# A change to a kernel

A Trainium2 kernel in raw Bass. Each change is traced through the code before it is run; then its result is given, and at the end why.

## The inputs

From the reference program:

~~~python
kernel_name = 'mk_adj_seq_d1_adj_r2_26f61b'
~~~

The reference program's inputs, by name, type and shape:

~~~text
x: float32 [4096, 256]
adj: int32 [4096, 4096]
L0_gnn_Wq: float32 [256, 256]
L0_gnn_bq: float32 [256]
L0_gnn_Wk: float32 [256, 256]
L0_gnn_bk: float32 [256]
L0_gnn_Wv: float32 [256, 256]
L0_gnn_bv: float32 [256]
L0_gnn_Wo: float32 [256, 256]
L0_gnn_bo: float32 [256]
L0_gnn_W1: float32 [1024, 256]
L0_gnn_b1: float32 [1024]
L0_gnn_W2: float32 [256, 1024]
L0_gnn_b2: float32 [256]
L0_gnn_ln1_g: float32 [256]
L0_gnn_ln1_b: float32 [256]
L0_gnn_ln2_g: float32 [256]
L0_gnn_ln2_b: float32 [256]
~~~

## The kernel

This version passes the check below. Parts that the changes do not touch are left out, as marked.

~~~python
from contextlib import ExitStack
import concourse.bass as bass
from concourse import mybir
ALU = mybir.AluOpType
ACT = mybir.ActivationFunctionType
F32 = mybir.dt.float32
I32 = mybir.dt.int32
U32 = mybir.dt.uint32
AX_X = mybir.AxisListType.X
P = 128
N = 4096
D = 256
# ... lines 13 to 16 left out
TILES = N // P
GROUP = 4
GROUPS = TILES // GROUP
KC = D // P
# ... lines 21 to 24 left out
BANK = 512
BANKS = 8
FOUND = 8
EDGES = [[0, 27, 94, 203, 353, 543, 774, 1047, 1360, 1713, 2108, 2544, 3020, 3537, N],
         [0, 448, 1792, N], [0, 448, 1792, N], [0, 1024, N]] + [[0, 1024, N]] * 4 + [[0, N]] * (TILES - 8)
ROOM = [16] + [8] * (TILES - 1)
CHUNKS = [1] + [2] * 7 + [3] * 4 + [2] * (TILES - 12)
NSEG = [len(e) - 1 for e in EDGES]
# ... lines 33 to 40 stand in the diff
        out.append(out[-1] + v)
    return out
KV_AT = [0, NCH[0], 0, NCH[2]] + [NCH[2] + NCH[3], NCH[0], 0, NCH[2]] * (TILES // GROUP - 1)
# ... lines 44 to 46 left out
class At:
# ... lines 48 to 50 left out
        self.g0 = g0 + j // GROUP
        self.rep = GROUP * self.g0 + self.j
        self.par = self.rep % 2
# ... lines 54 to 67 left out
    def next(self):
        return At(self.g, self.j + 1, self.g0)
def build(nc, x, xT, adj, wqkvT, bq, bk, bqkv, woT, bo, w1T, b1, w2T, b2, g1, be1, g2, be2, out):
    with ExitStack() as ctx:
        def sb(name, shape, dt=F32):
            return ctx.enter_context(nc.sbuf_tensor(name, shape, dt))
        def sem(name):
            return ctx.enter_context(nc.semaphore(name))
        def flat(ap):
            return ap.rearrange("p a b -> p (a b)")
        ps = ctx.enter_context(nc.psum_tensor("ps", [P, BANKS, BANK], F32))
        QE, SMALL, ELL, POST, ME, ACC = 0, 2, 3, 4, 6, 7
# ... lines 80 to 83 left out
        bias_qkv = sb("bias_qkv", [P, 3 * D])
# ... lines 85 to 87 left out
        rows = {n: sb("row_" + n, [P, D]) for n in ("bo", "b2", "g1", "be1", "g2", "be2")}
        ident = sb("ident", [P, P])
        not_ident = sb("not_ident", [P, P])
        before = sb("before", [P, P])
# ... lines 92 to 100 left out
        q_all = sb("q_all", [P, TILES, D])
        kv_dram = nc.dram_tensor("kv_table", (N, 2 * D), F32, kind="Internal").ap()
        kv_self = [sb(f"kv_self{i}", [P, 2 * D]) for i in range(2)]
        WORDS = FOUND + 2
        adj_buf = [sb(f"adj_buf{i}", [P, N + FOUND], I32) for i in range(2)]
# ... lines 106 to 124 left out
        kv_slots = sb("kv_slots", [P, NCH[0] + NCH[1], 2 * D])
# ... lines 126 to 137 left out
        s_const = sem("s_const")
# ... lines 139 to 144 left out
        s_qkv_ps = sem("s_qkv_ps")
        s_qkv_raw = sem("s_qkv_raw")
        s_qkv = sem("s_qkv")
        s_kv_out = [sem("s_kv_out0"), sem("s_kv_out1")]
# ... lines 149 to 164 left out
        onehot_ready = sem("onehot_ready")
# ... lines 166 to 182 left out
        acc_ps = sem("acc_ps")
        recip_ready = sem("recip_ready")
        ctx_ready = sem("ctx_ready")
# ... lines 186 to 193 stand in the diff
            "ffT": [P, FC, GROUP * P], "stats": [P, GROUP, 6], "mv": [P, GROUP, 2], "rstd": [P, GROUP], "spare": [P, 1],
        }
        x_h1 = sb("post_x_h1", [P, 2, GROUP, D])
# ... lines 197 to 204 stand in the diff
        lots = words + NCH[0] * P
        picked_of = [ff_flat[:, lots:lots + NCH[0] * ROOM[0]], picked[:]]
        absent_of = [ff_flat[:, lots + NCH[0] * ROOM[0]:lots + 2 * NCH[0] * ROOM[0]], absent[:]]
        onehot_of = [x_h1[:].rearrange("p a b c -> p (a b c)")[:, 0:NCH[0] * P].rearrange("p (c n) -> p c n", n=P),
                     onehot[0][:], onehot[1][:]]
        gKT = q_all[:].rearrange("p t d -> p (t d)").rearrange("p (k n) -> p k n", k=KC)
# ... lines 211 to 218 stand in the diff
        gV = g_small[:, KC * P + 8 * P:KC * P + 8 * P + TILES * DK].rearrange("p (t d) -> p t d", d=DK)
        gstat = sb("gstat", [P, 4])
        gpost = {"g": 1, **{n: (v[:, 0:1] if n in ("ctx", "x", "h1", "stats", "mv", "rstd") else v) for n, v in views.items()},
                 **post_signals("g_")}
        gpost["ctxT"] = post_buffers["ctxT"][:, :, 0:P]
        gpost["ffT"] = post_buffers["ffT"][:, :, 0:P]
# ... lines 225 to 229 left out
        CONSTS = 18
# ... lines 231 to 235 left out
        def wait(eng, s, value):
            if not isinstance(value, int) or value > 0:
                eng.wait_ge(s, value)
# ... lines 239 to 243 left out
        def lists(q, u):
            if q.rep == 0:
                return first_idx[:, u, :]
            at = unit_range(q) + u - NSEG[0]
            return flat(idx_all[:, bass.ds(at, 1), :]) if not isinstance(at, int) else idx_all[:, at, :]
        def kv(q):
# ... lines 250 to 262 stand in the diff
            for u in reversed(range(q.nseg)):
                lo, hi = cols[u], cols[u + 1]
                part = a[:, lo:hi + FOUND]
# ... lines 266 to 288 left out
        def count_act(act, q):
            act.wait_ge(diag_clear, q.t + 1)
            wait(act, counted, q.t)
            for u in range(q.nseg):
                lo, hi = EDGES[q.rep][u], EDGES[q.rep][u + 1]
                last = nc.scalar.activation(counted_out[:, lo:hi], adj_buf[q.par][:, lo:hi], ACT.Copy,
                                            accum_out=per_unit(counts, q, u))
            last.then_inc(counted, 1)
# ... lines 297 to 301 left out
        def starts_over(dve, g, g0):
            dve.wait_ge(counted, (g + 1) * GROUP)
            if g0 == 0:
                n0 = NSEG[0]
                nc.vector.tensor_scalar(over[:, 0:n0], counts[:, 0:n0], float(ROOM[0]), None, ALU.is_gt)
                n = U_AT[GROUP]
                nc.vector.tensor_scalar(over[:, n0:n], counts[:, n0:n], float(FOUND), None, ALU.is_gt).then_inc(over_ready, 1)
            else:
                c, n = units_of(counts, g, g0)
                nc.vector.tensor_scalar(units_of(over, g, g0)[0], c, float(FOUND), None, ALU.is_gt).then_inc(over_ready, 1)
        def starts_pe(pe, g, g0):
            c, n = units_of(counts, g, g0)
            pe.wait_ge(over_ready, g + 1)
            wait(pe, starts_ready, g)
            if isinstance(g, int):
                pe.wait_ge(counted, (g + 1) * GROUP)
            nc.tensor.matmul(ps[:, SMALL, 0:n], before[:], c, start=True, stop=True)
            nc.tensor.matmul(ps[:, SMALL, n:2 * n], all_ones[:], c, start=True, stop=True)
            nc.tensor.matmul(ps[:, SMALL, 2 * n:3 * n], all_ones[:], units_of(over, g, g0)[0], start=True, stop=True).then_inc(starts_ps, 1)
        def starts_dve(dve, g, g0):
# ... lines 322 to 324 left out
            nc.vector.tensor_scalar(mid, c, -0.5, 0.5, ALU.mult, ALU.add).then_inc(starts_link, 1)
# ... lines 326 to 335 left out
            else:
                there = bass.ds(at - NSEG[0], n) if not isinstance(at, int) else slice(at - NSEG[0], at - NSEG[0] + n)
                here = bass.ds(at, n) if not isinstance(at, int) else slice(at, at + n)
                nc.vector.tensor_copy(idx_all[:, there, FOUND], small[:, 0:n])
                nc.vector.tensor_tensor(bad[:, 0, here], small[:, n:2 * n], holds[:, here], ALU.is_gt)
# ... lines 341 to 348 stand in the diff
                last = nc.scalar.activation(flat(rt_of[buf(q)])[:, u * w:(u + 1) * w], edge_no[:, 0:w], ACT.Abs,
                                            bias=per_unit(neg_mid, q, u))
            last.then_inc(distance, 1)
        def rt_dve(dve, q):
            dve.wait_ge(distance, q.t + 1)
            for u in range(q.nseg):
                w = q.per * P
                part = flat(rt_of[buf(q)])[:, u * w:(u + 1) * w]
                last = nc.vector.tensor_scalar(part, part, per_unit(half, q, u), None, ALU.is_le)
            last.then_inc(rt_ready, 1)
        def lists_pe(pe, q, prefixes):
            pe.wait_ge(rt_ready, q.t + 1)
            pe.wait_ge(starts_ready, prefixes)
            wait(pe, onehot_ready, q.t)
            w = q.room + 2
            for c in range(q.nch):
                last = nc.tensor.matmul(ps[:, SMALL, c * w:(c + 1) * w], rt_of[buf(q)][:, c, :], lists(q, c // q.per),
                                        start=True, stop=True)
            last.then_inc(lists_ps, 1)
        def hot(q):
            return slot_hot[q.par][:, 0:q.nch * q.room].rearrange("p (c k) -> p c k", k=q.room)
        def cols_dve(dve, q):
            w = q.room + 2
            at = ps[:, SMALL, 0:q.nch * w].rearrange("p (c w) -> p c w", w=w)
            dve.wait_ge(lists_ps, q.t + 1)
            slots = slot_of[q.par][:, 0:q.nch]
            nc.vector.tensor_tensor(slots.rearrange("p (u c) -> p u c", c=q.per),
                                    edge_col[:, 0:q.per].unsqueeze(1).to_broadcast([P, q.nseg, q.per]),
                                    at[:, :, q.room].rearrange("p (u c) -> p u c", c=q.per), ALU.subtract).then_inc(slots_ready, 1)
            nc.vector.tensor_copy(row_of[q.par][:, 0:q.nch], at[:, :, q.room + 1])
            dve.wait_ge(slots_ready, q.t + 1)
            nc.vector.tensor_tensor(hot(q), slot_no[:, 0:q.room].unsqueeze(1).to_broadcast([P, q.nch, q.room]),
                                    slots.unsqueeze(2).to_broadcast([P, q.nch, q.room]), ALU.is_equal).then_inc(hot_ready, 1)
            dve.wait_ge(hot_ready, q.t + 1)
            wait(dve, cols_ready, q.t)
            pick = picked_of[1 if q.rep else 0][:, 0:q.nch * q.room].rearrange("p (c k) -> p c k", k=q.room)
            nc.vector.tensor_tensor(pick, hot(q), at[:, :, 0:q.room], ALU.mult).then_inc(picked_ready, 1)
            dve.wait_ge(picked_ready, q.t + 1)
            with nc.allow_low_precision(reason="one whole number below 4096 and zeros"):
                nc.vector.tensor_reduce(col_of[q.par][:, 0:q.nch], pick, AX_X, ALU.add).then_inc(cols_ready, 1)
        def onehot_dve(dve, q):
            wait(dve, acc_ps, q.t - 1)
            for c in range(q.nch):
                last = nc.vector.tensor_scalar(onehot_of[buf(q)][:, c, :], row_1[:], row_of[q.par][:, c:c + 1], None, ALU.is_equal)
            last.then_inc(onehot_ready, 1)
        def gather_pool(pool, q):
# ... lines 395 to 397 left out
            else:
                wait(pool, acc_ps, q.t - 3)
# ... lines 400 to 405 left out
        def self_load(act, q):
            wait(act, acc_ps, q.t - 1)
            rows_at = bass.ds(q.t * P, P) if not isinstance(q.t, int) else slice(q.t * P, (q.t + 1) * P)
# ... lines 409 to 422 left out
        def scores_dve(dve, q):
            dve.wait_ge(gathered[q.par], (q.total(G_AT) + q.nch) * 16)
            for bank, c0, n, place, number in fills(q):
                dve.wait_ge(qe_ps, number + 1)
                wait(dve, scores_ready, number if place == 0 else number - 1)
                nc.vector.tensor_tensor(product[place % 2][:, 0:n, :], ps[:, bank, 0:n * D].rearrange("p (c d) -> p c d", d=D),
                                        kv(q)[:, c0:c0 + n, 0:D], ALU.mult).then_inc(product_ready, 1)
                dve.wait_ge(product_ready, number + 1)
                if c0 == 0:
                    wait(dve, below_ready, q.t - 1)
                nc.vector.tensor_reduce(s_e[q.par][:, c0:c0 + n, :].rearrange("p c h -> p (c h)"),
                                        product[place % 2][:, 0:n, :].rearrange("p c (h d) -> p (c h) d", d=DK), AX_X, ALU.add
                                        ).then_inc(scores_ready, 1)
# ... lines 436 to 448 left out
        def ell_pe(pe, q):
# ... lines 450 to 452 left out
            for u in range(q.nseg):
                for c in range(q.per):
                    k = u * q.per + c
                    bank, off = ELL + u * w // BANK, u * w % BANK
# ... lines 457 to 517 left out
        def post_store(sp, q, n, t):
            sp.wait_ge(q["final"], n + 1)
            sp.dma_start(out_rows[:, bass.ds(t, q["g"]), :] if not isinstance(t, int) else out_rows[:, t:t + q["g"], :], q["h1"]
                         ).then_inc(q["stored"], 16)
# ... lines 522 to 531 left out
        def post_pe_attn(pe, q, n, bank):
# ... lines 533 to 537 left out
            last.then_inc(q["attn_ps"], 1)
        def post_pe_h1(pe, q, n, bank):
            pe.wait_ge(q["h1_done"], n + 1)
            transposed(pe, q["h1"], q["g"], bank, q["h1T_ps"])
        def post_pe_ff(pe, q, n, bank, fs):
            for f in fs:
                if f == 0:
                    pe.wait_ge(q["h1T"], n + 1)
                if f >= 2:
                    pe.wait_ge(q["ff"], n * FC + f - 1)
                for k in range(KC):
                    last = nc.tensor.matmul(ps[:, bank + f % 2, 0:q["g"] * P], w1[:, k, f * P:(f + 1) * P], q["ctxT"][:, k, :],
                                            start=(k == 0), stop=(k == KC - 1))
                last.then_inc(q["ff_ps"], 1)
        def post_pe_out(pe, q, n, bank, js):
            for j in js:
                if j == 0:
                    pe.wait_ge(q["ff"], (n + 1) * FC)
# ... lines 556 to 558 left out
                if j == q["g"] - 1:
                    last.then_inc(q["out_ps"], 1)
        def post_act_copy(act, q, n, bank, ready, done):
            w = KC * q["g"] * P
            act.wait_ge(q[ready], n + 1)
            src = flat(ps[:, bank:bank + (w + BANK - 1) // BANK, :])[:, 0:w]
            nc.scalar.copy(q["ctxT"], src.rearrange("p (k n) -> p k n", k=KC)).then_inc(q[done], 1)
        def post_act_ff(act, q, n, bank, fs):
            for f in fs:
                act.wait_ge(q["ff_ps"], n * FC + f + 1)
                nc.scalar.activation(q["ffT"][:, f, :], ps[:, bank + f % 2, 0:q["g"] * P], ACT.Relu,
                                     bias=bias_1T[:, f:f + 1]).then_inc(q["ff"], 1)
        def post_dve_sum(dve, q, n, bank, k):
# ... lines 572 to 574 left out
            ps_ready, other, add, res, mv_done = ((q["attn_ps"], q["x_biased"], q["x"], q["res1"], q["mv1"]) if k == 0 else
# ... lines 576 to 578 left out
            if k == 0:
                wait(dve, q["stored"], n * 16)
            nc.vector.tensor_tensor(flat(q["h1"]), src, flat(add), ALU.add).then_inc(res, 1)
            dve.wait_ge(res, n + 1)
            for j in range(g):
                last = nc.vector.bn_stats(q["stats"][:, j, :], q["h1"][:, j, :])
            last.then_inc(q["link"], 1)
            dve.wait_ge(q["link"], n * 2 + 1 + k)
            nc.vector.memset(q["spare"], 0.0)
            for j in range(g):
                last = nc.vector.bn_aggr(q["mv"][:, j, :], q["stats"][:, j, :])
# ... lines 590 to 599 stand in the diff
            pool.wait_ge(q["x_loaded"], (n + 1) * 16)
            nc.gpsimd.tensor_tensor(q["x"], q["x"], wide("bo", q["g"]), ALU.add).then_inc(q["x_biased"], 1)
        def post_pool_rstd(pool, q, n, k):
# ... lines 603 to 616 stand in the diff
        def general_sync(sp):
            with sp.Fori(0, GROUPS) as c:
                sp.wait_ge(s_gkt, c * KC)
                sp.dma_start(gXT, xT_cols[:, :, bass.ds(c * GROUP * P, GROUP * P)]).then_inc(s_gx, 16)
            with sp.Fori(0, TILES) as t:
                sp.wait_ge(s_gqt_ps, t)
                sp.dma_start(gx, xT_cols[:, :, bass.ds(t * P, P)]).then_inc(s_gxq, 16)
                sp.wait_ge(s_gmask, t)
                sp.dma_start(gadj, adj[bass.ds(t * P, P), :]).then_inc(s_gadj, 16)
                for h in range(HEADS):
                    sp.wait_ge(s_gpv, t * HEADS + h)
                    sp.dma_start(gV, kv_dram.rearrange("(t p) d -> p t d", p=P)[:, :, D + h * DK:D + (h + 1) * DK]).then_inc(s_gv, 16)
                post_load(sp, gpost, t, t)
                post_store(sp, gpost, t, t)
            sp.wait_ge(gpost["stored"], TILES * 16)
        def general_pool(pool):
# ... lines 633 to 642 stand in the diff
                    act.wait_ge(s_gkt_ps, c * KC + part + 1)
                    nc.scalar.activation(gKT[:, part, bass.ds(c * GROUP * P, GROUP * P)], ps[:, part, :], ACT.Identity,
                                         bias=bias_kT[:, part:part + 1]).then_inc(s_gkt, 1)
            with act.Fori(0, TILES) as t:
# ... lines 647 to 651 left out
                for h in range(HEADS):
# ... lines 653 to 656 left out
                    for part in range(PT_PARTS):
                        act.wait_ge(s_gpt_ps, n * PT_PARTS + part + 1)
                        nc.scalar.copy(gPT, flat(ps[:, 0:PT_TILES * P // BANK, :])).then_inc(s_gpt, 1)
# ... lines 660 to 662 left out
        def general_pe(pe):
            with pe.Fori(0, GROUPS) as c:
                pe.wait_ge(s_gx, (c + 1) * 16)
                pe.wait_ge(s_gkt, c * KC)
# ... lines 667 to 671 left out
            pe.wait_ge(s_gkt, GROUPS * KC)
            with pe.Fori(0, TILES) as t:
                pe.wait_ge(gpost["res2"], t)
# ... lines 675 to 708 left out
        def general_dve(dve):
            with dve.Fori(0, TILES) as t:
                dve.wait_ge(s_gadj, (t + 1) * 16)
                nc.vector.tensor_tensor(gadj[:, bass.ds(t * P, P)], gadj[:, bass.ds(t * P, P)], ident[:], ALU.add).then_inc(s_gdiag, 1)
                dve.wait_ge(s_gdiag, t + 1)
                nc.vector.tensor_scalar(gmask, gadj, 0.0, NEG, ALU.is_equal, ALU.mult).then_inc(s_gmask, 1)
                dve.wait_ge(s_gmask, t + 1)
                for h in range(HEADS):
                    n = t * HEADS + h
                    dve.wait_ge(s_gscores, n + 1)
                    nc.vector.tensor_tensor(gS, flat(ps[:]), gmask, ALU.add).then_inc(s_gmasked, 1)
# ... lines 720 to 722 left out
                    nc.vector.tensor_scalar(gstat[:, 1:2], gstat[:, 0:1], -SCALE, None, ALU.mult).then_inc(s_gnm, 1)
# ... lines 724 to 727 left out
                    nc.vector.tensor_scalar(gpost["ctx"][:, 0, h * DK:(h + 1) * DK], ps[:, BANKS - 1, 0:DK], gstat[:, 3:4], None,
                                            ALU.mult).then_inc(s_gctx, 1)
# ... lines 730 to 733 left out
        def general(eng, path):
            eng.wait_ge(flag_ready, 1)
            eng.wait_ge(post["stored"], GROUPS * 16)
            raised = eng.value_load(flag[0:1, 0:1], min_val=0, max_val=1)
            with eng.If(raised > 0):
# ... lines 739 to 748 stand in the diff
        def _(sp):
            def load_adj(q):
                wait(sp, extracted, q.t - 1)
                wait(sp, counted, q.t - 1)
                rows_at = bass.ds(q.t * P, P) if not isinstance(q.t, int) else slice(q.t * P, (q.t + 1) * P)
                sp.dma_start(adj_buf[q.par][:, 0:N], adj[rows_at, :]).then_inc(adj_loaded[q.par], 16)
            load_adj(At(0, 0, 0))
            for c in range(2):
                sp.dma_start(xbuf[:, c], xT_cols[:, :, c * GROUP * P:(c + 1) * GROUP * P]).then_inc(s_x[c], 16)
# ... lines 758 to 764 left out
        def _(pool):
            for t, v in ((ident, 0.0), (neg_half, -0.5), (eps_col, EPS), (not_ident, 1.0), (before, 1.0), (all_ones, 1.0),
                         (ones8, 1)):
                nc.gpsimd.memset(t[:], v).then_inc(s_const, 1)
            for b in adj_buf:
                nc.gpsimd.memset(b[:, N:N + FOUND], 1).then_inc(s_const, 1)
            pool.wait_ge(s_const, 9)
            diagonal = [[-1, P]]
            nc.gpsimd.affine_select(out=ident[:], in_=ident[:], compare_op=ALU.not_equal, fill=1.0, base=0,
                                    pattern=diagonal, channel_multiplier=1).then_inc(s_const, 1)
            nc.gpsimd.affine_select(out=not_ident[:], in_=not_ident[:], compare_op=ALU.not_equal, fill=0.0, base=0,
                                    pattern=diagonal, channel_multiplier=1).then_inc(s_const, 1)
            nc.gpsimd.affine_select(out=before[:], in_=before[:], compare_op=ALU.is_gt, fill=0.0, base=0,
                                    pattern=[[1, P]], channel_multiplier=-1).then_inc(s_const, 1)
            exact = {"allow_small_or_imprecise_dtypes": True}
            nc.gpsimd.iota(row_1[:], [[1, P]], base=1, channel_multiplier=0, **exact).then_inc(s_const, 1)
            nc.gpsimd.iota(edge_no[:], [[1, 3 * P]], base=0, channel_multiplier=0, **exact).then_inc(s_const, 1)
            nc.gpsimd.iota(edge_col[:], [[P, 3]], base=0, channel_multiplier=1, **exact).then_inc(s_const, 1)
            nc.gpsimd.iota(slot_no[:], [[1, max(ROOM)]], base=0, channel_multiplier=0, **exact).then_inc(s_const, 1)
            nc.gpsimd.iota(first_idx[:, :, ROOM[0] + 1], [[0, NSEG[0]]], base=1, channel_multiplier=1, **exact).then_inc(s_const, 1)
            nc.gpsimd.iota(idx_all[:, :, FOUND + 1], [[0, UNITS - NSEG[0]]], base=1, channel_multiplier=1, **exact).then_inc(s_const, 1)
            u = 0
            while u < UNITS:
                t = [i for i in range(TILES) if U_AT[i] <= u < U_AT[i + 1]][0]
                end = t
                while end < TILES and CHUNKS[end] == CHUNKS[t]:
                    end += 1
# ... lines 792 to 817 stand in the diff
                n = g - 1
                for j in range(GROUP):
                    q = At(g, j, g0)
                    if q.rep + 2 < TILES:
                        gather_pool(pool, q.next().next())
                    if j == 0 and g0 > 1:
# ... lines 824 to 847 stand in the diff
        def _(act):
            for dst, src in ((wqkv, wqkvT.rearrange("(k p) n -> p k n", p=P)), (bias_qkv, bqkv.to_broadcast([P, 3 * D]))):
                act.dma_start(dst[:], src).then_inc(s_first_weights, 16)
            count_act(act, At(0, 0, 0))
            for dst, src in ((wo, woT.rearrange("(k p) n -> p k n", p=P)),
                             (w1, w1T.rearrange("(k p) n -> p k n", p=P)), (w2, w2T.rearrange("(k p) n -> p k n", p=P)),
                             (bias_qT, bq), (bias_kT, bk), (bias_1T, b1)):
# ... lines 855 to 886 stand in the diff
                    q = At(g, j, g0)
# ... lines 888 to 906 stand in the diff
                        post_load(act, post, g, g * GROUP)
            loops(act, group)
            n = GROUPS - 1
            post_act_copy(act, post, n, POST, "ctxT_ps", "ctxT_done")
            post_act_copy(act, post, n, POST, "h1T_ps", "h1T")
            post_act_ff(act, post, n, POST, range(FC))
            general(act, general_act)
        @block.tensor
        def _(pe):
# ... lines 916 to 922 stand in the diff
                    for r in range(GROUP):
                        bank = 6 * (r % 2)
                        wait(pe, s_qkv_raw, (i * 2 + half_no) * GROUP + r - 1)
                        for at, cols in ((bank, slice(D, 3 * D)), (bank + 1, slice(0, D))):
                            for k in range(KC):
                                last = nc.tensor.matmul(ps[:, at, 0:cols.stop - cols.start], xbuf[:, half_no, k, r * P:(r + 1) * P],
# ... lines 929 to 945 stand in the diff
            def group(g, g0):
                n = g - 1
# ... lines 948 to 959 stand in the diff
                        post_pe_ctx(pe, post, n, POST, ctx_ready, g * GROUP)
# ... lines 961 to 972 stand in the diff
                        me_pe(pe, q.next())
                    if q.rep + 2 < TILES and FILLS[q.rep + 2] > 2:
# ... lines 975 to 986 stand in the diff
            post_pe_attn(pe, post, n, POST)
            post_pe_h1(pe, post, n, POST)
            post_pe_ff(pe, post, n, POST, range(FC))
            post_pe_out(pe, post, n, POST, range(GROUP))
            general(pe, general_pe)
        @block.vector
        def _(dve):
            dve.wait_ge(s_const, CONSTS)
            dve.wait_ge(s_holds, HOLDS)
# ... lines 996 to 1036 stand in the diff
                    if g0 > 1 and j == 0:
                        post_dve_sum(dve, post, n - 1, POST, 1)
                    if later and j == 1:
# ... lines 1040 to 1046 stand in the diff
                    if later and j == 1:
                        post_dve_norm(dve, post, n, 0)
# ... lines 1049 to 1057 stand in the diff
                    post_dve_sum(dve, post, n, POST, k)
                    post_dve_norm(dve, post, n, k)
            nc.vector.tensor_reduce(flag_f[:], flat(bad[:]), AX_X, ALU.max).then_inc(flag_link, 1)
# ... lines 1061 to 1094 left out
~~~

## The check

Each version is built for the chip and then run in the instruction-level simulator with its race detector on. The run must end, and the outputs must be finite and agree with the reference within bounds. A version can fail by a data race, a semaphore race, a deadlock, NaN or inf, wrong values, a read of memory that it has not written, or a refusal by the build. The simulator fills memory that was never written with NaN and refuses most reads of bytes that still belong to an earlier tile.

## Change 1, to the kernel above

~~~diff
--- before.py
+++ after.py
@@ -33,8 +33,9 @@
 NCH = [NSEG[t] * CHUNKS[t] for t in range(TILES)]
 FILLS = [(c + 1) // 2 for c in NCH]
 UNITS = sum(NSEG)
-AHEAD = 16
-LAG = 2
+AHEAD = 12
+LAG = 9
+COUNTING = GROUPS - AHEAD // GROUP
 def running(values):
     out = [0]
     for v in values:
@@ -186,8 +187,8 @@
         flag_link = sem("flag_link")
         flag_ready = sem("flag_ready")
         def post_signals(name):
-            signals = ("x_loaded x_biased ctxT_ps ctxT_done attn_ps res1 mv1 rstd1 norm1 h1_done h1T_ps h1T "
-                       "ff_ps ff h1_b2 out_ps res2 mv2 rstd2 norm2 final stored link plink").split()
+            signals = ("x_loaded x_biased ctxT_ps ctxT_done attn_ps res1 mv1 rstd1 norm h1_done h1T_ps h1T "
+                       "ff_ps ff h1_b2 out_ps res2 mv2 rstd2 final stored link plink").split()
             return {n: sem(name + n) for n in signals}
         post_shapes = {
             "ctx": [P, GROUP, D], "ctxT": [P, KC, GROUP * P], "x": [P, GROUP, D], "h1": [P, GROUP, D],
@@ -197,8 +198,8 @@
         post_buffers = {n: sb("post_" + n, s) for n, s in post_shapes.items() if n not in ("x", "h1")}
         views = {**{n: b[:] for n, b in post_buffers.items()}, "x": x_h1[:, 0], "h1": x_h1[:, 1]}
         post = {"g": GROUP, **views, **post_signals("p_")}
+        xbuf = flat(kv_slots[:, 12:16, :]).rearrange("p (b k n) -> p b k n", b=2, k=KC)
         ff_flat = flat(post_buffers["ffT"][:])
-        xbuf = ff_flat[:, 0:2 * KC * GROUP * P].rearrange("p (b k n) -> p b k n", b=2, k=KC)
         words = NCH[0] * ROOM[0] * HEADS
         spread_of = [ff_flat[:, 0:words], spread[:]]
         rt_of = [ff_flat[:, words:words + NCH[0] * P].rearrange("p (c n) -> p c n", n=P), rt[0][:], rt[1][:]]
@@ -211,8 +212,9 @@
         gmask = flat(kv_slots[:])[:, 0:N]
         gS = adj_buf[1][:, 0:N].bitcast(F32)
         gadj = adj_buf[0][:, 0:N]
-        gXT = xbuf[:, 0]
-        gx = xbuf[:, 1, :, 0:P]
+        g_xbuf = ff_flat[:, 0:2 * KC * GROUP * P].rearrange("p (b k n) -> p b k n", b=2, k=KC)
+        gXT = g_xbuf[:, 0]
+        gx = g_xbuf[:, 1, :, 0:P]
         g_small = flat(kv_slots[:])[:, N:]
         gQT = g_small[:, 0:KC * P].rearrange("p (k n) -> p k n", k=KC)
         gPT = g_small[:, KC * P:KC * P + 8 * P]
@@ -250,13 +252,15 @@
             return kv_slots[:, KV_AT[q.rep]:KV_AT[q.rep] + q.nch, :]
         def buf(q):
             return 0 if q.rep == 0 else 1 + q.par
-        def extract_dve(dve, q, n):
+        def clear_dve(dve, q):
             a = adj_buf[q.par]
-            cols = EDGES[q.rep]
             dve.wait_ge(adj_loaded[q.par], (q.g * 2 + q.j // 2 + 1) * 16)
             diag = a[:, bass.ds(q.t * P, P)] if not isinstance(q.t, int) else a[:, q.t * P:(q.t + 1) * P]
             wait(dve, extracted, q.t)
             nc.vector.tensor_tensor(diag, diag, not_ident[:], ALU.mult).then_inc(diag_clear, 1)
+        def extract_dve(dve, q, n):
+            a = adj_buf[q.par]
+            cols = EDGES[q.rep]
             dve.wait_ge(diag_clear, q.t + 1)
             if not isinstance(q.t, int):
                 nc.vector.memset(spare_dve[:, q.j:q.j + 1], 0.0)
@@ -341,8 +345,6 @@
                 nc.vector.tensor_copy(bad[:, 1, here], small[:, 2 * n:3 * n]).then_inc(starts_ready, 1)
         def distance_act(act, q):
             wait(act, me_ps, q.t - 1)
-            if q.rep == 0:
-                act.wait_ge(s_qkv_ps, TILES)
             act.wait_ge(starts_ready, q.g + 1)
             for u in range(q.nseg):
                 w = q.per * P
@@ -590,10 +592,16 @@
             last.then_inc(mv_done, 1)
         def post_dve_norm(dve, q, n, k):
             dve.wait_ge(q["rstd2" if k else "rstd1"], n + 1)
+            scale, shift = (rows["g2"], rows["be2"]) if k else (rows["g1"], rows["be1"])
             for j in range(q["g"]):
-                last = nc.vector.tensor_scalar(q["h1"][:, j, :], q["h1"][:, j, :], q["mv"][:, j, 0:1], q["rstd"][:, j:j + 1],
-                                               ALU.subtract, ALU.mult)
-            last.then_inc(q["norm2" if k else "norm1"], 1)
+                h = q["h1"][:, j, :]
+                last = nc.vector.scalar_tensor_tensor(h, h, q["mv"][:, j, 0:1], scale[:], ALU.subtract, ALU.mult)
+            last.then_inc(q["norm"], 1)
+            dve.wait_ge(q["norm"], n * 2 + 1 + k)
+            for j in range(q["g"]):
+                h = q["h1"][:, j, :]
+                last = nc.vector.scalar_tensor_tensor(h, h, q["rstd"][:, j:j + 1], shift[:], ALU.mult, ALU.add)
+            last.then_inc(q["final" if k else "h1_done"], 1)
         def wide(name, g):
             return rows[name][:].unsqueeze(1).to_broadcast([P, g, D])
         def post_pool_bias(pool, q, n):
@@ -603,14 +611,8 @@
             g = q["g"]
             pool.wait_ge(q["mv2" if k else "mv1"], n + 1)
             nc.gpsimd.tensor_tensor(q["rstd"], q["mv"][:, :, 1], eps_col[:, 0:g], ALU.add).then_inc(q["plink"], 1)
-            pool.wait_ge(q["plink"], n * 4 + 2 * k + 1)
+            pool.wait_ge(q["plink"], n * 2 + k + 1)
             nc.gpsimd.tensor_tensor(q["rstd"], q["rstd"], neg_half[:, 0:g], ALU.pow).then_inc(q["rstd2" if k else "rstd1"], 1)
-        def post_pool_affine(pool, q, n, k):
-            g = q["g"]
-            pool.wait_ge(q["norm2" if k else "norm1"], n + 1)
-            nc.gpsimd.tensor_tensor(q["h1"], q["h1"], wide("g2" if k else "g1", g), ALU.mult).then_inc(q["plink"], 1)
-            pool.wait_ge(q["plink"], n * 4 + 2 * k + 2)
-            nc.gpsimd.tensor_tensor(q["h1"], q["h1"], wide("be2" if k else "be1", g), ALU.add).then_inc(q["final" if k else "h1_done"], 1)
         def post_pool_b2(pool, q, n):
             pool.wait_ge(q["h1T_ps"], n + 1)
             nc.gpsimd.tensor_tensor(q["h1"], q["h1"], wide("b2", q["g"]), ALU.add).then_inc(q["h1_b2"], 1)
@@ -633,10 +635,8 @@
             with pool.Fori(0, TILES) as t:
                 post_pool_bias(pool, gpost, t)
                 post_pool_rstd(pool, gpost, t, 0)
-                post_pool_affine(pool, gpost, t, 0)
                 post_pool_b2(pool, gpost, t)
                 post_pool_rstd(pool, gpost, t, 1)
-                post_pool_affine(pool, gpost, t, 1)
         def general_act(act):
             with act.Fori(0, GROUPS) as c:
                 for part in range(KC):
@@ -739,10 +739,12 @@
                 path(eng)
             eng.wait_ge(flag_ready, 1)
         def loops(eng, group):
-            for g in range(4):
+            for g in range(3):
                 group(g, g)
-            with eng.Fori(4, GROUPS - 1) as g:
-                group(g, 4)
+            with eng.Fori(3, COUNTING) as g:
+                group(g, 3)
+            with eng.Fori(COUNTING, GROUPS - 1) as g:
+                group(g, COUNTING)
             group(GROUPS - 1, GROUPS - 1)
         block = ctx.enter_context(nc.Block())
         @block.sync
@@ -792,26 +794,29 @@
                 nc.gpsimd.memset(holds[:, u:U_AT[end]], float(CHUNKS[t] * P)).then_inc(s_holds, 1)
                 u = U_AT[end]
             pool.wait_ge(s_first_weights, 2 * 16)
-            def add_biases(t, par):
-                pool.wait_ge(s_qkv_raw, t + 1)
-                q_at = q_all[:, bass.ds(t, 1), :] if not isinstance(t, int) else q_all[:, t:t + 1, :]
-                nc.gpsimd.tensor_tensor(q_at, q_at, bias_qkv[:, 0:D].unsqueeze(1), ALU.add)
-                nc.gpsimd.tensor_tensor(kv_self[par][:], kv_self[par][:], bias_qkv[:, D:3 * D], ALU.add).then_inc(s_qkv, 1)
-                pool.wait_ge(s_qkv, t + 1)
-                rows_at = bass.ds(t * P, P) if not isinstance(t, int) else slice(t * P, (t + 1) * P)
-                pool.dma_start(kv_dram[rows_at, :], kv_self[par][:]).then_inc(s_kv_out[par], 16)
+            kv_groups = kv_dram.rearrange("(t p) d -> p t d", p=P)
             def project_pair(i, last):
                 for half_no in range(2):
+                    first = (i * 2 + half_no) * GROUP
                     for r in range(GROUP):
-                        add_biases((i * 2 + half_no) * GROUP + r, r % 2)
+                        t = first + r
+                        pool.wait_ge(s_qkv_raw, t + 1)
+                        q_at = q_all[:, bass.ds(t, 1), :] if not isinstance(t, int) else q_all[:, t:t + 1, :]
+                        nc.gpsimd.tensor_tensor(q_at, q_at, bias_qkv[:, 0:D].unsqueeze(1), ALU.add)
+                        kv_at = kv_slots[:, half_no * GROUP + r, :]
+                        nc.gpsimd.tensor_tensor(kv_at, kv_at, bias_qkv[:, D:3 * D], ALU.add).then_inc(s_qkv, 1)
                     if not last:
-                        cols = ((i + 1) * 2 + half_no) * GROUP * P
+                        cols = first * P + 2 * GROUP * P
                         pool.dma_start(xbuf[:, half_no], xT_cols[:, :, bass.ds(cols, GROUP * P)]).then_inc(s_x_later[half_no], 16)
+                    pool.wait_ge(s_qkv, first + GROUP)
+                    there = bass.ds(first, GROUP) if not isinstance(first, int) else slice(first, first + GROUP)
+                    pool.dma_start(kv_groups[:, there, :], kv_slots[:, half_no * GROUP:(half_no + 1) * GROUP, :]
+                                   ).then_inc(s_kv_out[half_no], 16)
             with pool.Fori(0, GROUPS // 2 - 1) as i:
                 project_pair(i, False)
             project_pair(GROUPS // 2 - 1, True)
-            for par in range(2):
-                pool.wait_ge(s_kv_out[par], TILES // 2 * 16)
+            for half_no in range(2):
+                pool.wait_ge(s_kv_out[half_no], GROUPS // 2 * 16)
             gather_pool(pool, At(0, 0, 0))
             gather_pool(pool, At(0, 1, 0))
             def group(g, g0):
@@ -824,24 +829,19 @@
                         post_pool_rstd(pool, post, n - 1, 1)
                     if j == 1 and g0 > 0:
                         post_pool_rstd(pool, post, n, 0)
-                    if j == 0 and g0 > 1:
-                        post_pool_affine(pool, post, n - 1, 1)
-                        post_store(pool, post, n - 1, (n - 1) * GROUP)
                     if j == 0 and g0 > 0:
                         post_pool_bias(pool, post, n)
-                    if j == 1 and g0 > 0:
-                        post_pool_affine(pool, post, n, 0)
+                    if j == 0 and g0 > 1:
+                        post_store(pool, post, n - 1, (n - 1) * GROUP)
                     if j == 2 and g0 > 0:
                         post_pool_b2(pool, post, n)
             loops(pool, group)
+            post_pool_bias(pool, post, GROUPS - 1)
             for n in (GROUPS - 2, GROUPS - 1):
                 if n == GROUPS - 1:
-                    post_pool_bias(pool, post, n)
                     post_pool_rstd(pool, post, n, 0)
-                    post_pool_affine(pool, post, n, 0)
                     post_pool_b2(pool, post, n)
                 post_pool_rstd(pool, post, n, 1)
-                post_pool_affine(pool, post, n, 1)
                 post_store(pool, post, n, n * GROUP)
             general(pool, general_pool)
         @block.scalar
@@ -855,32 +855,25 @@
                 act.dma_start(dst[:], src).then_inc(s_weights, 16)
             for name, src in (("bo", bo), ("b2", b2), ("g1", g1), ("be1", be1), ("g2", g2), ("be2", be2)):
                 act.dma_start(rows[name][:], src.to_broadcast([P, D])).then_inc(s_weights, 16)
-            def take(t, par, i):
+            def take(t):
+                c = t // GROUP
                 act.wait_ge(s_qkv_ps, t + 1)
-                wait(act, s_kv_out[par], i * 16)
-                nc.scalar.copy(kv_self[par][:], ps[:, 6 * par, :])
-                q_at = q_all[:, bass.ds(t, 1), :] if not isinstance(t, int) else q_all[:, t:t + 1, :]
-                nc.scalar.copy(q_at, ps[:, 6 * par + 1:6 * par + 2, 0:D]).then_inc(s_qkv_raw, 1)
-            for i in range(LAG):
-                take(2 * i, 0, i)
-                take(2 * i + 1, 1, i)
-            def take_and_count(g, g0):
-                for j in range(GROUP):
-                    i = g * GROUP + j + LAG
-                    if GROUP * g0 + j + LAG < TILES // 2:
-                        take(i * 2, 0, i)
-                        take(i * 2 + 1, 1, i)
-                    if GROUP * g0 + j > 0:
-                        count_act(act, At(g, j, g0))
-            take_and_count(0, 0)
-            take_and_count(1, 1)
-            take_and_count(2, 2)
-            take_and_count(3, 3)
-            for par in range(2):
-                act.wait_ge(s_kv_out[par], TILES // 2 * 16)
+                wait(act, s_kv_out[c % 2], c // 2 * 16)
+                bank = 6 * (t % 2)
+                nc.scalar.copy(kv_slots[:, t % (2 * GROUP), :], ps[:, bank, :])
+                nc.scalar.copy(q_all[:, t, :], ps[:, bank + 1, 0:D]).then_inc(s_qkv_raw, 1)
+            for t in range(TILES):
+                take(t)
+                i = (t - LAG) // 2 + 1
+                if t == 2 * GROUP * (GROUPS // 2 - 1) - 1:
+                    distance_act(act, At(0, 0, 0))
+                    distance_act(act, At(0, 1, 0))
+                if t >= LAG and (t - LAG) % 2 == 0 and i < AHEAD:
+                    count_act(act, At(i // GROUP, i % GROUP, i // GROUP))
+            for half_no in range(2):
+                act.wait_ge(s_kv_out[half_no], GROUPS // 2 * 16)
             self_load(act, At(0, 0, 0))
-            distance_act(act, At(0, 0, 0))
-            distance_act(act, At(0, 1, 0))
+            distance_act(act, At(0, 2, 0))
             def group(g, g0):
                 n = g - 1
                 for j in range(GROUP):
@@ -888,19 +881,25 @@
                     later = g0 > 0
                     if q.rep + 1 < TILES:
                         self_load(act, q.next())
-                    if q.rep + 2 < TILES:
-                        distance_act(act, q.next().next())
                     if later and j == 2:
-                        post_act_copy(act, post, n, POST, "h1T_ps", "h1T")
+                        post_act_ff(act, post, n, POST, range(0, 2))
                     if later and j == 3:
-                        post_act_ff(act, post, n, POST, range(6, 8))
+                        post_act_ff(act, post, n, POST, range(7, 8))
                     probs_act(act, q)
+                    if g0 < COUNTING and j != 2:
+                        count_act(act, At(g, j + AHEAD, g0))
                     if later and j == 0:
                         post_act_copy(act, post, n, POST, "ctxT_ps", "ctxT_done")
                     if later and j == 2:
-                        post_act_ff(act, post, n, POST, range(0, 6))
-                    if g0 < 4:
+                        post_act_ff(act, post, n, POST, range(2, 5))
+                    if q.rep + 3 < TILES:
+                        distance_act(act, q.next().next().next())
+                    if g0 < COUNTING and j == 2:
                         count_act(act, At(g, j + AHEAD, g0))
+                    if later and j == 1:
+                        post_act_copy(act, post, n, POST, "h1T_ps", "h1T")
+                    if later and j == 2:
+                        post_act_ff(act, post, n, POST, range(5, 7))
                     if j == 3:
                         wait(act, post["res1"], g)
                         act.wait_ge(acc_ps, 1)
@@ -916,7 +915,7 @@
             pe.wait_ge(s_first_weights, 2 * 16)
             def project(i):
                 for half_no in range(2):
-                    if isinstance(i, int):
+                    if isinstance(i, int) and i == 0:
                         pe.wait_ge(s_x[half_no], 16)
                     else:
                         pe.wait_ge(s_x_later[half_no], i * 16)
@@ -929,17 +928,20 @@
                                                         wqkv[:, k, cols], start=(k == 0), stop=(k == KC - 1))
                         last.then_inc(s_qkv_ps, 1)
             project(0)
-            with pe.Fori(1, GROUPS // 2) as i:
+            with pe.Fori(1, GROUPS // 2 - 1) as i:
                 project(i)
+            pe.wait_ge(s_const, CONSTS)
+            for g in range(2):
+                starts_pe(pe, g, g)
+            project(GROUPS // 2 - 1)
+            t0, t1 = At(0, 0, 0), At(0, 1, 0)
+            lists_pe(pe, t0, 2)
+            pe.wait_ge(onehot_ready, 1)
+            starts_pe(pe, 2, 2)
+            lists_pe(pe, t1, 3)
             pe.wait_ge(s_qkv, TILES)
             pe.wait_ge(s_weights, 16 * WEIGHT_DMAS)
-            pe.wait_ge(s_const, CONSTS)
-            for g in range(4):
-                starts_pe(pe, g, g)
-            t0, t1 = At(0, 0, 0), At(0, 1, 0)
-            lists_pe(pe, t0, 4)
             spread_queries_pe(pe, t0)
-            lists_pe(pe, t1, 4)
             ell_pe(pe, t0)
             me_pe(pe, t0)
             spread_queries_pe(pe, t1)
@@ -948,12 +950,12 @@
                 for j in range(GROUP):
                     q = At(g, j, g0)
                     later = g0 > 0
+                    if later and j == 2:
+                        post_pe_ff(pe, post, n, POST, range(0, 2))
+                    if later and j == 3:
+                        post_pe_ff(pe, post, n, POST, range(7, 8))
                     if q.rep + 2 < TILES:
-                        lists_pe(pe, q.next().next(), g + 4 if g0 < 4 else GROUPS)
-                    if later and j == 2:
-                        post_pe_h1(pe, post, n, POST)
-                    if later and j == 3:
-                        post_pe_ff(pe, post, n, POST, range(6, 8))
+                        lists_pe(pe, q.next().next(), g + 3 if g0 < COUNTING else GROUPS)
                     if q.rep + 1 < TILES:
                         ell_pe(pe, q.next())
                     if later and j == 0:
@@ -961,12 +963,12 @@
                     if q.rep + 2 < TILES and FILLS[q.rep + 2] <= 2:
                         spread_queries_pe(pe, q.next().next())
                     if later and j == 2:
-                        post_pe_ff(pe, post, n, POST, range(0, 3))
+                        post_pe_ff(pe, post, n, POST, range(2, 4))
                     if later and j == 3:
                         post_pe_out(pe, post, n, POST, range(0, 1))
                     sum_pe(pe, q)
                     if later and j == 2:
-                        post_pe_ff(pe, post, n, POST, range(3, 4))
+                        post_pe_ff(pe, post, n, POST, range(4, 5))
                     if later and j == 3:
                         post_pe_out(pe, post, n, POST, range(1, 2))
                     if q.rep + 1 < TILES:
@@ -975,12 +977,14 @@
                         spread_queries_pe(pe, q.next().next())
                     if later and j == 0:
                         post_pe_attn(pe, post, n, POST)
+                    if later and j == 1:
+                        post_pe_h1(pe, post, n, POST)
                     if later and j == 2:
-                        post_pe_ff(pe, post, n, POST, range(4, 6))
+                        post_pe_ff(pe, post, n, POST, range(5, 7))
                     if later and j == 3:
                         post_pe_out(pe, post, n, POST, range(2, 4))
-                if g0 < 4:
-                    starts_pe(pe, g + 4, g0 + 4)
+                if g0 < COUNTING:
+                    starts_pe(pe, g + 3, g0 + 3)
             loops(pe, group)
             n = GROUPS - 1
             post_pe_ctx(pe, post, n, POST, ctx_ready, TILES)
@@ -996,41 +1000,44 @@
             def extract(g, j, g0):
                 q = At(g, j, g0)
                 extract_dve(dve, q, q.total(HUNT_AT))
-            for g in range(2):
+            def search(g):
                 for j in range(GROUP):
+                    clear_dve(dve, At(g, j, g))
                     extract(g, j, g)
                 starts_over(dve, g, g)
-            with dve.Fori(2, 4) as g:
-                for j in range(GROUP):
-                    extract(g, j, 2)
-                starts_over(dve, g, 2)
-            for g in range(4):
-                starts_dve(dve, g, g)
+            search(0)
+            search(1)
+            starts_dve(dve, 0, 0)
+            starts_dve(dve, 1, 1)
             t0, t1 = At(0, 0, 0), At(0, 1, 0)
             rt_dve(dve, t0)
+            rt_dve(dve, t1)
+            search(2)
             cols_dve(dve, t0)
             onehot_dve(dve, t0)
-            rt_dve(dve, t1)
+            starts_dve(dve, 2, 2)
+            cols_dve(dve, t1)
+            onehot_dve(dve, t1)
             scores_dve(dve, t0)
             self_dve(dve, t0)
             spread_dve(dve, t0)
-            cols_dve(dve, t1)
             top_dve(dve, t0)
-            onehot_dve(dve, t1)
             def group(g, g0):
                 n = g - 1
                 for j in range(GROUP):
                     q = At(g, j, g0)
                     later = g0 > 0
                     q1, q2 = q.next(), q.next().next()
+                    if q1.rep < TILES:
+                        scores_dve(dve, q1)
                     if q2.rep < TILES:
                         rt_dve(dve, q2)
-                    if q1.rep < TILES:
-                        scores_dve(dve, q1)
                     below_dve(dve, q)
                     if q1.rep < TILES:
                         self_dve(dve, q1)
                         spread_dve(dve, q1)
+                    if g0 < COUNTING:
+                        clear_dve(dve, At(g, j + AHEAD, g0))
                     if q2.rep < TILES:
                         cols_dve(dve, q2)
                     weight_dve(dve, q)
@@ -1040,7 +1047,7 @@
                         post_dve_sum(dve, post, n, POST, 0)
                     if q1.rep < TILES:
                         top_dve(dve, q1)
-                    if g0 < 4:
+                    if g0 < COUNTING:
                         extract(g, j + AHEAD, g0)
                     if g0 > 1 and j == 0:
                         post_dve_norm(dve, post, n - 1, 1)
@@ -1049,9 +1056,9 @@
                     ctx_dve(dve, q)
                     if q2.rep < TILES:
                         onehot_dve(dve, q2)
-                if g0 < 4:
-                    starts_over(dve, g + 4, g0 + 4)
-                    starts_dve(dve, g + 4, g0 + 4)
+                if g0 < COUNTING:
+                    starts_over(dve, g + 3, g0 + 3)
+                    starts_dve(dve, g + 3, g0 + 3)
             loops(dve, group)
             for n in (GROUPS - 2, GROUPS - 1):
                 for k in ((1,) if n == GROUPS - 2 else (0, 1)):
~~~

### Trace

1. Hunks in order.
- Constants: `AHEAD` 12, `LAG` 9, `COUNTING` = 8-3 = 5.
- Semaphores: `norm1`/`norm2` merge into `norm`.
- `xbuf` moves from `ffT` to `kv_slots[:, 12:16]`; the general path gets `g_xbuf`.
- `clear_dve` is split from `extract_dve`.
- `distance_act` loses its `s_qkv_ps` wait.
- `post_dve_norm` takes over the affine; `plink` counts 2 per group.
- `loops`: 0,1,2, Fori(3,5), Fori(5,7), 7.
- Pool: k/v staged in `kv_slots[:, 0:8]`, stored four tiles at a time; bias and store reordered.
- ACT: takes unrolled, counts interleaved, `distance_act` runs three tiles ahead, FF pieces moved.
- PE and DVE: prologues and group order changed.

2. Shapes. `NCH` starts 14, 6, 6, 4, so `kv_slots` has 20 slots. Slots 12 to 15 hold 4*512 = 2048 words; `xbuf` needs 2*2*512 = 2048. Staging uses 0 to 7, so they are disjoint. No new SBUF tensor appears.

3. Can gathers land on live `xbuf` or staging? Tile 0 writes slots 0-13, tile 1 writes 14-19. Pool first waits `s_kv_out` at `GROUPS // 2 * 16` = 64 on both halves. The last of those stores follows `s_qkv` 32, after `s_qkv_raw` 32, after every projection matmul. Closed.

4. Staging reuse. `take(8)` has c=2 and waits `s_kv_out[0]` 16, the first store from slots 0-3. `take(31)`, c=7, waits `s_kv_out[1]` 48. The next store on a half follows takes that waited for the previous one, so its increments cannot mix. The store waits `s_qkv` first+4. Banks `6 * (t % 2)` match PE's `6 * (r % 2)`.

5. x loads. Pool loads trips i=0,1,2, giving `s_x_later` 48. PE's last `project(3)` waits 3*16 = 48; `project(0)` still uses `s_x`. Column `first * P + 2 * GROUP * P` is group 2(i+1)+half. The load follows `s_qkv_raw` for the last tile of that half, so its readers are done.

6. Prologue deadlock? ACT counts i=(t-9)//2+1: tile 1 at t=9, tile 3 at t=13, tile 7 at t=21, tile 8 at t=23, tile 11 at t=29; i=12 is excluded. DVE's `search(1)` needs `counted` 8, met at t=21. At t=23 ACT runs distance 0 and 1, needing `starts_ready` 1. PE finished projections 0..23 and issues `starts_pe` 0 and 1 before `project(3)`. `over_ready` 2 comes from `search(1)`. DVE then runs `starts_dve` 0, 1 and `rt_dve` 0, 1. ACT's count of tile 8 needs `diag_clear` 9, from `search(2)` after those; its count precedes `starts_over(2)`, which needs 12, met by takes to t=29 that `project(3)` feeds. No cycle.

7. Bank SMALL in the prologue. `lists_pe(t0, 2)` waits `starts_ready` 2. `starts_pe(2)` would overwrite what `cols_dve(t0)` reads, but `pe.wait_ge(onehot_ready, 1)` follows cols on DVE. `lists_pe(t1, 3)` waits `starts_ready` 3. Tile 0's list width is 14*18 = 252, within a bank.

8. The removed `s_qkv_ps` wait protected `xbuf` under `rt_of[0]` in `ffT`; the input is no longer there. `edge_no` is ordered through `starts_ready`, since DVE waited `CONSTS`.

9. `distance_act(At(0, 2, 0))` waits `me_ps` 1. PE's `me_pe(t0)` is in its prologue, fed by DVE prologue work and `self_load` of tile 0, already issued. Nothing printed there needs group 0 of ACT.

10. Middle trip: distance t+3 waits `me_ps` t+2, so `me_pe(t+1)`. That is in PE group t, after `sum_pe(t)`, whose probabilities ACT issued earlier. At j=2 PE's f=4 precedes `me_pe`; it needs `ff` n*8+3, met by ACT f=0..2. ACT f=4 is before distance and PE supplies it after `sum_pe`. PE f=6 needs f=0..4; f=7 needs f=0..6. PE pieces 0-2, 2-4, 4-5, 5-7, 7-8 and ACT pieces 0-2, 2-5, 5-7, 7-8 cover eight each.

11. `rt_dve(q2)` now follows `scores_dve(q1)`. Does that starve PE? Queries for q1 are issued in the preceding PE group, or the prologue for tile 1, before `lists_pe(q2)`; a spread with more than two fills is released by DVE reaching `scores_dve(q1)`, which needs no rt of q2.

12. Counting: tile t+12's clear needs its load, gated by `extracted` and `counted` t+11. At j=3 that count is the j=2 one, after distance, already passed. Clear waits `extracted` t+12 and `extract` waits `diag_clear`. Groups 0..4 count tiles 12..31.

13. Prefixes: before group g, `starts_ready` is 3+g; `lists_pe` waits g+3. From group 5, all 8 exist. `starts_pe(g+3)` waits `over_ready`, issued after DVE's last `cols_dve`, so SMALL is free. Loop shapes from tile 12 are uniform: one segment, two chunks.

14. Norm: first pass (h-mean)*scale, second (..)*rstd+shift, the same affine. `norm` goes 2n+1 for k=0, 2n+2 for k=1; DVE runs (n-1,1) at j=0 and (n,0) at j=1, so the waits match. `plink` follows the same order. The mid-wait covers the same-engine read-after-write that the Trainium skill's VectorE page says the DRAIN leaves unsafe. All operands start at partition 0 in SBUF.

15. Who orders the `rows` g1, be1 for DVE, now its new reader? DMAs raise `s_weights`; PE waits `16 * WEIGHT_DMAS` before `spread_queries_pe(t0)`, and DVE waits `qe_ps` in `scores_dve(t0)`. Closed transitively.

16. h1: PE transposes after `h1_done`, `post_pool_b2` after `h1T_ps`, sum 1 after that, store after `final`. Next sum waits `stored`. POST is free for the earlier `post_pe_h1`, since `h1_done` follows DVE's read of attn. Pool bias at j=0 needs x loaded at the last group's j=3, which waited `res1`. Pool's store waits `final`, from DVE's norm at j=0, whose rstd Pool has already issued. At the tail, bias 7 needs only `x_loaded` 128, issued in ACT group 7.

17. The bodies of `spread_queries_pe`, `me_pe`, `ell_pe` and `post_load` are left out, so their waits are not judged. Every printed count closes. The riskiest new access is `xbuf` and staging inside `kv_slots`, closed by `pool.wait_ge(s_kv_out[half_no], GROUPS // 2 * 16)`; next is the early distance, closed by `wait(act, me_ps, q.t - 1)`. The forecast is a pass.

Verdict before the run: it passes the check (chance of passing: 85 in 100).

### Result

The version passed the check.

## Why change 1 passed

A near version deadlocked:

~~~text
DeadlockException: Deadlock detected!
simulate(): machine quiescent with 57 timeline(s) still parked — deadlock:
  core 0 I-1093: parked on SemWait { wait: SyncWait { sync_type: semaphore, id: 115, ant_name: Some("diag_clear"), wait_mode: sem_ge_imm, wait_value: Some(9), wait_reg: None }, receive_overhead_ns: 4 }
  core 0 I-2170: parked on SemWait { wait: SyncWait { sync_type: semaphore, id: 109, ant_name: Some("s_qkv_raw"), wait_mode: sem_ge_imm, wait_value: Some(25), wait_reg: None }, receive_overhead_ns: 29 }
[cut]
~~~

From that version to this one:

~~~diff
--- before.py
+++ after.py
@@ -866,9 +866,9 @@
                 take(t)
                 i = (t - LAG) // 2 + 1
+                if t == 2 * GROUP * (GROUPS // 2 - 1) - 1:
+                    distance_act(act, At(0, 0, 0))
+                    distance_act(act, At(0, 1, 0))
                 if t >= LAG and (t - LAG) % 2 == 0 and i < AHEAD:
                     count_act(act, At(i // GROUP, i % GROUP, i // GROUP))
-                if t == 24:
-                    distance_act(act, At(0, 0, 0))
-                    distance_act(act, At(0, 1, 0))
             for half_no in range(2):
                 act.wait_ge(s_kv_out[half_no], GROUPS // 2 * 16)
~~~

The easiest place to break is ACT's prologue at t = 23. There i = (23-9)//2+1 = 8, so `count_act` of tile 8 waits `diag_clear` 9. DVE supplies that only in `search(2)`, which it issues after `rt_dve(dve, t0)` and `rt_dve(dve, t1)`, and these wait `distance` 1 and 2. Both come from ACT.

This version issues the two `distance_act` calls under `if t == 2 * GROUP * (GROUPS // 2 - 1) - 1:`, t = 23, ahead of the count. They need `starts_ready` 1. PE can feed that, because it issues `starts_pe` 0 and 1 after projecting tiles 0 to 23 and before `project(GROUPS // 2 - 1)`.

The near version put them at `if t == 24:`, one take later than the count. ACT stops at `diag_clear` 9, the first parked wait. DVE therefore likely sits at `distance`; that line is cut. `take(24)` never runs, so `s_qkv_raw` stays at 24. The second line, a wait for 25, fits both Pool's wait for tile 24 and PE's for tile 26; the message does not name the engine. The rule, from the code and message: on in-order queues, a wait must not precede the instruction its producer needs.

The trace in hindsight. The forecast was right. Step 6 decided it, placing both distances before tile 8's count. Step 10 is false in "f=7 needs f=0..6": the wait is `ff` n*8+6, so f=0..5. Step 12 is false in "At j=3 that count is the j=2 one": `counted` t+11 covers tiles up to t+10, counted two steps earlier, at j=1. Neither slip changes an outcome. Step 17 names four of the left-out bodies; steps 9, 10, 11, 15 and 16 partly rest on them. The pass settles those doubts for the simulator only; a chip was not run.

To carry over. When waits and producers are re-interleaved in an unrolled prologue, compute the exact trip of each one and check that no wait precedes, on its own queue, an instruction its producer needs.
